# A change to a kernel

A Trainium2 kernel in raw Bass. Each change is traced through the code before it is run; then its result is given, and at the end why.

## The inputs

The reference program's inputs, by name, type and shape:

~~~text
x: float32 [16, 512, 512]
ctx_768: float32 [16, 120, 384]
g_xattn: float32 [1]
g_ffn: float32 [1]
L0_xattn_Wq: float32 [512, 512]
L0_xattn_bq: float32 [512]
L0_xattn_Wk: float32 [384, 512]
L0_xattn_bk: float32 [512]
L0_xattn_Wv: float32 [384, 512]
L0_xattn_bv: float32 [512]
L0_xattn_Wo: float32 [512, 512]
L0_xattn_bo: float32 [512]
L0_ffn_weight_q: int8 [512, 512]
L0_ffn_weight_scale: float32 [512]
L0_ffn_bias: float32 [512]
~~~

## The kernel

This version passes the check below. Parts that the changes do not touch are left out, as marked.

~~~python
from contextlib import ExitStack
import numpy as np
import concourse.bass as bass
from concourse import mybir
ALU = mybir.AluOpType
ACT = mybir.ActivationFunctionType
AX = mybir.AxisListType
F32 = mybir.dt.float32
F32R = mybir.dt.float32r
BF16 = mybir.dt.bfloat16
I8 = mybir.dt.int8
I32 = mybir.dt.int32
P = 128
HEADS = 16
DH = 32
ROWG = P // DH
BANK = 512
QRING = 5
LN_EPS = 1e-5
Q_EPS = 1e-6
Q_MAX = 127.0
MAGIC = 1.5 * 2.0 ** 23
def nth(n, per, k=0):
    return n * per + k + 1
def gated_layer(nc, x, x_t, ctx_t, consts_f32, consts_bf16, consts_pick, g_xattn, g_ffn, wq, bq, wk, bk, wv, bv, wo, bo,
                wq8, w_scale, w_bias, out):
    B, S, D = x.shape
    PAIRS, _, CT, KEYS2 = ctx_t.shape
    KEYS = KEYS2 // 2
    QT = S // P
    DT = D // P
    SCALE = float(DH) ** -0.5
    assert S == BANK and D == BANK and QT == 4 and DT == 4 and HEADS == DT * ROWG and B == 2 * PAIRS and B >= 4
    x_v = x.rearrange("b (t p) d -> b t p d", t=QT)
    out_v = out.rearrange("b (t p) d -> b t p d", t=QT)
    rstd_rows = nc.dram_tensor("rstd_rows", (2, S), F32).ap()
    rstd_v = rstd_rows.rearrange("h (t p) -> h p t", t=QT)
    with ExitStack() as ctx:
        def sb(name, shape, dt=F32):
            return ctx.enter_context(nc.sbuf_tensor(name, shape, dt))
        def ps(name, shape, dt=F32):
            return ctx.enter_context(nc.psum_tensor(name, shape, dt))
        def sem(name):
            return ctx.enter_context(nc.semaphore(name))
# ... lines 45 to 87 left out
        bank_a, bank_b = ps("bank_a", [P, BANK]), ps("bank_b", [P, BANK])
# ... lines 89 to 106 left out
        rows_ready = sem("rows_ready")
        x_stats, x_mean, x_pool = sem("x_stats"), sem("x_mean"), sem("x_pool")
        x_scaled, xt_hi_done, x_split = sem("x_scaled"), sem("xt_hi_done"), sem("x_split")
        ctx_hi_done, ctx_split = sem("ctx_hi_done"), sem("ctx_split")
        k_done, k_hi_done, k_split = sem("k_done"), sem("k_hi_done"), sem("k_split")
        q_done, q_hi_done, q_split = sem("q_done"), sem("q_hi_done"), sem("q_split")
        v_done, v_ready = sem("v_done"), sem("v_ready")
        a_done, max_done, max_split = sem("a_done"), sem("max_done"), sem("max_split")
        max_turned, max_copied = sem("max_turned"), sem("max_copied")
# ... lines 116 to 118 left out
        xb_ready = sem("xb_ready")
        proj_done, x1_ready = sem("proj_done"), sem("x1_ready")
        x1_stats, x1_mean, x1_pool = sem("x1_stats"), sem("x1_mean"), sem("x1_pool")
        cen_ready, amax_done, q_steps = sem("cen_ready"), sem("amax_done"), sem("q_steps")
# ... lines 123 to 132 left out
        REST = 5
        PAIR = 2 * DT
        STRIPS = [slice(r * DH, (r + 1) * DH) for r in range(ROWG)]
        def is_batch(n):
            return 0 <= n < B
        def keys_of(n):
            return slice((n % 2) * KEYS, (n % 2 + 1) * KEYS)
        def key_tiles(n):
            return n // 2, 2 * (n % 2), 2 * (n % 2) + 1
        def ring(n, j):
            return (n * DT + j) % QRING
        def x1_of(n):
            return x1 if n < B - 1 else xt
        def flat(tile):
            return tile[:].rearrange("p c n -> p (c n)")
        @block.sync
        def _(sp):
            def load(landed, dst, src):
                sp.dma_start(dst, src).then_inc(landed, 16)
            def rows(w):
                return w.rearrange("(c p) n -> p c n", p=P)
            def load_x(n, t):
                if n > 1 or t >= 2:
                    sp.wait_ge(x_stats, nth(n, QT, t) - 2)
                load(x_landed[t % 2], x_in[:, t % 2], x_v[n, t])
            def load_xt(n):
                if n > 0:
                    sp.wait_ge(x_split, nth(n - 1, DT, 3))
                load(xt_landed, xt[:], x_t[n])
            def store_rstd(n):
                sp.wait_ge(x_pool, nth(n, 2, 1))
                sp.dma_start(rstd_v[n % 2], ln_rstd[:], allow_slow_non_contiguous=True).then_inc(rstd_stored, 16)
            def load_rstd(n):
                sp.wait_ge(rstd_stored, 16 * (n + 1))
                if n > 0:
                    sp.wait_ge(x_scaled, nth(n - 1, DT, 3))
                load(rstd_landed, rstd_b[:], rstd_rows[n % 2].partition_broadcast(P))
            def load_residual(n, t):
                if n == B - 1:
                    sp.wait_ge(x_split, nth(n, DT, 3))
                elif n > 0:
                    sp.wait_ge(out_stored[t], 16 * n)
                else:
                    sp.wait_ge(wk_lo_done, CT)
                    sp.wait_ge(wq_mean, 1)
                load(r_landed[t] if n < B - 1 else last_landed[t], x1_of(n)[:, t], x_v[n, t])
            def load_ctx(pair):
                if pair > 0:
                    sp.wait_ge(ctx_split, pair)
                load(ctx_landed, ctx_sb[:], ctx_t[pair])
            def store(n, t):
                sp.wait_ge(out_ready, nth(n, QT, t))
                sp.dma_start(out_v[n, t], x1_of(n)[:, t]).then_inc(out_stored[t], 16)
            for t in range(QT):
                load(x0_landed[t], x0_stage[:, t], x_v[0, t])
            load(wq_landed, wq_stage[:], rows(wq))
            load_xt(0)
            load(bq_landed, bq_c[:], bq)
            load(bv_landed, bv_r[:], bv.partition_broadcast(P))
            load_x(1, 0)
            load_x(1, 1)
            store_rstd(0)
            load_rstd(0)
            load(ident_landed, ident_f[:], consts_f32)
            sp.wait_ge(x_stats, nth(0, QT, 3))
            load(wo_landed, wo_stage[:], rows(wo))
            load_x(1, 2)
            load_x(1, 3)
            sp.wait_ge(wq_lo_done, DT)
            load(wv_landed, wv_stage, rows(wv))
            store_rstd(1)
            load_xt(1)
            load_rstd(1)
            load(rest_landed, u_sb[:].bitcast(I32), rows(wq8))
            load(rest_landed, gbo_r[:], bo.partition_broadcast(P))
            load(rest_landed, gws_r[:], w_scale.partition_broadcast(P))
            load(rest_landed, gbias_r[:], w_bias.partition_broadcast(P))
            load(rest_landed, ident_b[:], consts_bf16)
            load_ctx(1)
            load_x(2, 0)
            load_x(2, 1)
            load_x(2, 2)
            load_x(2, 3)
            def step(i):
                e, m, n, f = i - 2, i - 1, i + 2, i + 3
                if is_batch(n):
                    load_xt(n)
                    store_rstd(n)
                if is_batch(e):
                    store(e, 1)
                if is_batch(n):
                    load_rstd(n)
                if is_batch(f):
                    load_x(f, 0)
                    load_x(f, 1)
                if is_batch(m):
                    load_residual(m, 1)
                if is_batch(e):
                    store(e, 2)
                if is_batch(m):
                    load_residual(m, 2)
                if is_batch(f):
                    load_x(f, 2)
                if is_batch(e):
                    store(e, 3)
                if is_batch(n) and n % 2 == 0 and n // 2 + 1 < PAIRS:
                    load_ctx(n // 2 + 1)
                if is_batch(f):
                    load_x(f, 3)
                if is_batch(m):
                    load_residual(m, 3)
                    store(m, 0)
                if i < B - 1:
                    load_residual(i, 0)
            for i in range(0, B):
                if i == B - 1:
                    for t in range(QT):
                        load_residual(i, t)
                step(i)
            for t in range(1, QT):
                store(B - 2, t)
            for t in range(QT):
                store(B - 1, t)
            for t in range(QT):
                sp.wait_ge(out_stored[t], 16 * B)
        @block.tensor
        def _(pe):
            PASSES = 3
            def three(out_ap, stat, mov, first=True, last=True):
                for p, (a, b) in enumerate(((0, 0), (0, 1), (1, 0))):
                    ins = pe.matmul(out_ap, stat[a], mov[b], start=first and p == 0, stop=last and p == PASSES - 1)
                return ins
            def project_q(n, j, bank):
                cols = slice(j * P, (j + 1) * P)
                for c in range(DT):
                    if j == 0:
                        pe.wait_ge(x_split, nth(n, DT, c))
                        if n == 0:
                            pe.wait_ge(wq_lo_done, c + 1)
                    ins = three(bank[:], (wq_hi[:, c, cols], wq_lo[:, c, cols]), (xt_hi[:, c], xt_lo[:, c]),
                                c == 0, c == DT - 1)
                ins.then_inc(q_done, 1)
            def project_k(pair, j, bank):
                pe.wait_ge(ctx_split, pair + 1)
                cols = slice(j * P, (j + 1) * P)
                for c in range(CT):
                    ins = three(bank[:, 0:KEYS2], (wk_hi[:, c, cols], wk_lo[:, c, cols]), (ctx_hi[:, c], ctx_lo[:, c]),
                                c == 0, c == CT - 1)
                ins.then_inc(k_done, 1)
            def project_v(n, bank):
                pe.wait_ge(ctx_split, n // 2 + 1)
                for c in range(CT):
                    ins = three(bank[0:KEYS, :], (ctx_hi[:, c, keys_of(n)], ctx_lo[:, c, keys_of(n)]),
                                (wv_hi[:, c], wv_lo[:, c]), c == 0, c == CT - 1)
                ins.then_inc(v_done, 1)
            def scores_by_query(n, j):
                pe.wait_ge(q_split, nth(n, DT, j))
                pe.wait_ge(k_split, nth(n // 2, DT, j))
                q = (q_hi, q_lo)
                k = (k_hi[n // 2 % 2], k_lo[n // 2 % 2])
                for t in range(QT):
                    for p, (a, b) in enumerate(((0, 0), (1, 0), (0, 1))):
                        for r in range(ROWG):
                            ins = pe.matmul(scores[:, r, t * KEYS:(t + 1) * KEYS],
                                            q[a][STRIPS[r], ring(n, j), t * P:(t + 1) * P],
                                            k[b][STRIPS[r], j, keys_of(n)], start=p == 0, stop=p == PASSES - 1)
                ins.then_inc(a_done, 1)
            def turn_max(n, bank):
                pe.wait_ge(max_split, nth(n, 2, 1))
                for t in range(QT):
                    ins = pe.transpose(bank[:, t * P:(t + 1) * P],
                                       neg_max[:, t * ROWG:(t + 1) * ROWG].rearrange("p r c -> p (r c)").bitcast(F32),
                                       ident_f[:])
                ins.then_inc(max_turned, 1)
            def scores_by_key(i, j):
                q = (q_hi, q_lo)
                k = (k_hi[i // 2 % 2], k_lo[i // 2 % 2])
                for p, (a, b) in enumerate(((0, 0), (0, 1), (1, 0))):
                    for r in range(ROWG):
                        pe.matmul(scores[0:KEYS, r], k[a][STRIPS[r], j, keys_of(i)], q[b][STRIPS[r], ring(i, j)],
                                  start=p == 0, stop=False)
                for r in range(ROWG):
                    rows = slice(r * DH, r * DH + PAIR)
                    ins = pe.matmul(scores[0:KEYS, r], pick[rows, j:j + 1].broadcast_to([PAIR, KEYS]), neg_max_t[rows],
                                    start=False, stop=True)
                ins.then_inc(s_done, 1)
            def attend(i, j):
                pe.wait_ge(p_ready, nth(i, DT, j))
                if i > 0 or j > 0:
                    pe.wait_ge(o_norm, nth(i, DT, j) - 1)
                for r in range(ROWG):
                    h = slice((j * ROWG + r) * DH, (j * ROWG + r + 1) * DH)
                    pe.matmul(pv_ps[STRIPS[r], :], v_sb[i % 3][0:KEYS, h], probs[0:KEYS, r], start=True, stop=True)
                for r in range(ROWG):
                    ins = pe.matmul(sum_ps[STRIPS[r], :], ones_f[0:KEYS, :], probs[0:KEYS, r], start=True, stop=True)
                ins.then_inc(pv_done, 1)
            def project_o(m, t, bank):
                toks = slice(t * P, (t + 1) * P)
                for c in range(DT):
                    ins = three(bank[:], (o_hi[:, c, toks], o_lo[:, c, toks]), (wo_hi[:, c], wo_lo[:, c]),
                                c == 0, c == DT - 1)
                ins.then_inc(proj_done, 1)
            def turn_z(m, h, bank):
                turned = bank[:].bitcast(BF16)
                for t in (2 * h, 2 * h + 1):
                    pe.wait_ge(z_ready, nth(m, QT, t))
                    for c in range(DT):
                        at = (t % 2) * D + c * P
                        ins = pe.transpose(turned[:, at:at + P], z_b[t % 2][:, c * P:(c + 1) * P], ident_b[:])
                ins.then_inc(z_turned, 1)
            def quantised_layer(m, t, bank):
                pe.wait_ge(zt_ready, nth(m, 2, t // 2))
                for c in range(DT):
                    ins = pe.matmul(bank[:], zt[:, t % 2, c], w8_b[:, c], start=c == 0, stop=c == DT - 1)
                ins.then_inc(ffn_done, 1)
            def step(i):
                e, m, b, n = i - 2, i - 1, i + 1, i + 2
                pair, k0, k1 = key_tiles(n)
                pe.wait_ge(max_copied, nth(i, 1))
                scores_by_key(i, 0)
                if is_batch(m):
                    pe.wait_ge(o_split, nth(m, DT, 3))
                    if is_batch(b):
                        pe.wait_ge(q_split, nth(b, DT, 0))
                    else:
                        pe.wait_ge(x1_ready, nth(e, QT, 3))
                    project_o(m, 0, bank_a)
                pe.wait_ge(v_ready, nth(i, 1))
                if is_batch(e):
                    pe.wait_ge(u_ready, nth(e, QT, 1))
                attend(i, 0)
                if is_batch(e):
                    turn_z(e, 1, bank_b)
                if is_batch(b):
                    scores_by_query(b, 0)
                    if is_batch(e):
                        pe.wait_ge(zt_ready, nth(e, 2, 1))
                    project_q(b, 1, bank_b)
                if is_batch(e):
                    pe.wait_ge(x1_ready, nth(m, QT, 0))
                    quantised_layer(e, 2, bank_a)
                if is_batch(b):
                    pe.wait_ge(max_done, nth(b, DT, 0))
                scores_by_key(i, 1)
                if is_batch(e):
                    if is_batch(b):
                        pe.wait_ge(q_split, nth(b, DT, 1))
                    quantised_layer(e, 3, bank_b)
                if is_batch(m):
                    if is_batch(e):
                        pe.wait_ge(u_ready, nth(e, QT, 2))
                    else:
                        pe.wait_ge(x1_ready, nth(m, QT, 0))
                    project_o(m, 1, bank_a)
                attend(i, 1)
                if is_batch(n):
                    if is_batch(e):
                        pe.wait_ge(u_ready, nth(e, QT, 3))
                    else:
                        pe.wait_ge(q_split, nth(b, DT, 1))
                    project_k(pair, k0, bank_b)
                if is_batch(b):
                    scores_by_query(b, 1)
                if is_batch(n):
                    if is_batch(m):
                        pe.wait_ge(x1_ready, nth(m, QT, 1))
                    else:
                        pe.wait_ge(q_split, nth(b, DT, 0))
                    project_k(pair, k1, bank_a)
                if is_batch(b):
                    if is_batch(n):
                        pe.wait_ge(k_split, nth(pair, DT, k0))
                    else:
                        pe.wait_ge(u_ready, nth(e, QT, 3))
                    project_q(b, 2, bank_b)
                if is_batch(b):
                    pe.wait_ge(max_done, nth(b, DT, 1))
                else:
                    pe.wait_ge(p_ready, nth(i, DT, 1))
                scores_by_key(i, 2)
                if is_batch(m):
                    if is_batch(n):
                        pe.wait_ge(k_split, nth(pair, DT, k1))
                    else:
                        pe.wait_ge(x1_ready, nth(m, QT, 1))
                    project_o(m, 2, bank_a)
                attend(i, 2)
                if is_batch(m):
                    if is_batch(b):
                        pe.wait_ge(q_split, nth(b, DT, 2))
                    else:
                        pe.wait_ge(u_ready, nth(e, QT, 3))
                    turn_z(m, 0, bank_b)
                if is_batch(b):
                    scores_by_query(b, 2)
                    if is_batch(m):
                        pe.wait_ge(zt_ready, nth(m, 2, 0))
                    else:
                        pe.wait_ge(q_split, nth(b, DT, 2))
                    project_q(b, 3, bank_b)
                if is_batch(m):
                    pe.wait_ge(x1_ready, nth(m, QT, 2))
                    quantised_layer(m, 0, bank_a)
                if is_batch(b):
                    pe.wait_ge(max_done, nth(b, DT, 2))
                else:
                    pe.wait_ge(p_ready, nth(i, DT, 2))
                scores_by_key(i, 3)
                if is_batch(m):
                    pe.wait_ge(u_ready, nth(m, QT, 0))
                    project_o(m, 3, bank_a)
                attend(i, 3)
                if is_batch(b):
                    scores_by_query(b, 3)
                if is_batch(n):
                    pe.wait_ge(q_split, nth(b, DT, 3))
                    project_v(n, bank_b)
                    if is_batch(m):
                        pe.wait_ge(x1_ready, nth(m, QT, 3))
                    else:
                        pe.wait_ge(k_split, nth(pair, DT, k1))
                    project_q(n, 0, bank_a)
                if is_batch(b):
                    if is_batch(n):
                        pe.wait_ge(v_ready, nth(n, 1))
                    else:
                        pe.wait_ge(q_split, nth(b, DT, 3))
                    turn_max(b, bank_b)
                if is_batch(m):
                    pe.wait_ge(o_norm, nth(i, DT, 3))
                    quantised_layer(m, 1, pv_ps)
            pe.wait_ge(consts_ready, 4)
            pe.wait_ge(wq_landed, 16)
            for c in range(DT):
                ins = pe.matmul(pv_ps[:], mean_of, wq_stage[:, c], start=c == 0, stop=c == DT - 1)
            ins.then_inc(wq_mean, 1)
            pe.wait_ge(wk_lo_done, CT)
            for j in range(DT):
                project_k(0, j, scores[:, j])
            project_q(0, 0, bank_a)
            project_q(0, 1, bank_b)
            scores_by_query(0, 0)
            project_q(0, 2, sum_ps)
            pe.wait_ge(max_done, nth(0, DT, 0))
            scores_by_query(0, 1)
            pe.wait_ge(wq_centred, DT)
            project_q(0, 3, pv_ps)
            pe.wait_ge(max_done, nth(0, DT, 1))
            scores_by_query(0, 2)
            pe.wait_ge(wv_lo_done, CT)
            project_v(0, bank_a)
            pe.wait_ge(q_split, nth(0, DT, 1))
            project_v(1, bank_b)
            pe.wait_ge(max_done, nth(0, DT, 2))
            scores_by_query(0, 3)
            pe.wait_ge(v_ready, nth(0, 1))
            project_q(1, 0, bank_a)
            pe.wait_ge(v_ready, nth(1, 1))
            pe.wait_ge(ident_landed, 16)
            turn_max(0, bank_b)
            pe.wait_ge(pick_ready, 1)
            step(0)
# ... lines 495 to 505 left out
            project_o(m, 2, scores[:, 2])
            pe.wait_ge(x1_ready, nth(e, QT, 3))
            quantised_layer(e, 2, bank_a)
            project_o(m, 3, scores[:, 3])
# ... lines 510 to 521 left out
        def _(act):
            def load(landed, dst, src):
                act.dma_start(dst, src).then_inc(landed, 16)
            def high_x(n, c):
                act.wait_ge(x_scaled, nth(n, DT, c))
                if n > 0:
                    act.wait_ge(q_done, nth(n - 1, DT, 3))
                act.activation(xt_hi[:, c], xt[:, c], ACT.Copy).then_inc(xt_hi_done, 1)
            def high_ctx(pair):
                act.wait_ge(ctx_landed, 16 * (pair + 1))
                if pair > 0:
                    act.wait_ge(v_done, nth(2 * pair - 1, 1))
                act.activation(flat(ctx_hi), flat(ctx_sb), ACT.Copy).then_inc(ctx_hi_done, 1)
            def high_k(pair, j, bank):
                act.wait_ge(k_done, nth(pair, DT, j))
                act.activation(k_hi[pair % 2][:, j], bank[:, 0:KEYS2], ACT.Identity,
                               bias=bk_c[:, j:j + 1]).then_inc(k_hi_done, 1)
            def high_q(n, j, bank):
                act.wait_ge(q_done, nth(n, DT, j))
                act.activation(q_hi[:, ring(n, j)], bank[:], ACT.Identity, bias=bq_c[:, j:j + 1]).then_inc(q_hi_done, 1)
            def copy_max(n, bank):
                act.wait_ge(max_turned, nth(n, 1))
                act.activation(neg_max_t[:], bank[:], ACT.Copy).then_inc(max_copied, 1)
            def exponentials(i, j):
                act.wait_ge(s_done, nth(i, DT, j))
                if i > 0 or j > 0:
                    act.wait_ge(pv_done, nth(i, DT, j) - 1)
                act.activation(probs[0:KEYS], scores[0:KEYS], ACT.Exp, scale=SCALE).then_inc(p_ready, 1)
            def log_sums(i, j):
                act.wait_ge(pv_done, nth(i, DT, j))
                if i > 0 or j > 0:
                    act.wait_ge(o_norm, nth(i, DT, j) - 1)
                act.activation(inv_sum[:], sum_ps[:], ACT.Ln).then_inc(log_done, 1)
            def invert_sums(i, j):
                act.wait_ge(log_done, nth(i, DT, j))
                act.activation(inv_sum[:], inv_sum[:], ACT.Exp, scale=-1.0).then_inc(inv_ready, 1)
            def high_o(i, j):
                act.wait_ge(o_norm, nth(i, DT, j))
                if i > 0:
                    act.wait_ge(proj_done, nth(i - 1, QT, 3))
                act.activation(o_hi[:, j], on[:, j], ACT.Copy).then_inc(o_hi_done, 1)
            def centre(m, t):
                act.wait_ge(x1_mean, nth(m, QT, t))
                if m > 0 or t >= 2:
                    act.wait_ge(z_ready, nth(m, QT, t) - 2)
                act.activation(cen[t % 2][:], x1_of(m)[:, t], ACT.Identity, scale=-1.0,
                               bias=x1_mv[:, t, 0:1]).then_inc(cen_ready, 1)
            def integers(m, t):
                act.wait_ge(scaled, nth(m, QT, t))
                if m > 0 or t >= 2:
                    act.wait_ge(z_turned, nth(m, 2, t // 2) - 1)
                act.activation(z_b[t % 2][:], cen[t % 2][:], ACT.Copy, bias=-MAGIC).then_inc(z_ready, 1)
            def copy_zt(m, h, bank):
                act.wait_ge(z_turned, nth(m, 2, h))
                if m > 0 or h > 0:
                    act.wait_ge(ffn_done, nth(m, QT, 2 * h) - 1)
                act.activation(zt[:].rearrange("p t c s -> p (t c s)"), bank[:].bitcast(BF16), ACT.Copy).then_inc(zt_ready, 1)
            def step(i):
                e, m, b, n = i - 2, i - 1, i + 1, i + 2
                pair, k0, k1 = key_tiles(n)
                exponentials(i, 0)
                if is_batch(n) and n % 2 == 0:
                    high_ctx(n // 2)
                if is_batch(m):
                    centre(m, 0)
                log_sums(i, 0)
                if is_batch(e):
                    copy_zt(e, 1, bank_b)
                invert_sums(i, 0)
                if is_batch(b):
                    high_q(b, 1, bank_b)
                exponentials(i, 1)
                if is_batch(m):
                    centre(m, 1)
                log_sums(i, 1)
                invert_sums(i, 1)
                if is_batch(n):
                    high_k(pair, k0, bank_b)
                    high_k(pair, k1, bank_a)
                if is_batch(m):
                    integers(m, 0)
                    integers(m, 1)
                if is_batch(b):
                    high_q(b, 2, bank_b)
                exponentials(i, 2)
                if is_batch(m):
                    centre(m, 2)
                log_sums(i, 2)
                if is_batch(m):
                    copy_zt(m, 0, bank_b)
                invert_sums(i, 2)
                if is_batch(b):
                    high_q(b, 3, bank_b)
                if is_batch(n):
                    for c in range(DT):
                        high_x(n, c)
                exponentials(i, 3)
                high_o(i, 0)
                high_o(i, 1)
                if is_batch(m):
                    centre(m, 3)
                log_sums(i, 3)
                invert_sums(i, 3)
                high_o(i, 2)
                high_o(i, 3)
                if is_batch(m):
                    integers(m, 2)
                    integers(m, 3)
                if is_batch(n):
                    high_q(n, 0, bank_a)
                if is_batch(b):
                    copy_max(b, bank_b)
            load(gates_landed, gates[:, 0:1], g_xattn.partition_broadcast(P))
            load(gates_landed, gates[:, 1:2], g_ffn.partition_broadcast(P))
            load(wk_landed, wk_stage, wk.rearrange("(c p) n -> p c n", p=P))
            load(ctx_landed, ctx_sb[:], ctx_t[0])
            load(bk_landed, bk_c[:], bk)
            load(picks_landed, picks[:], consts_pick)
            act.wait_ge(gates_landed, 32)
            act.activation(gates[:], gates[:], ACT.Tanh).then_inc(gates_ready, 1)
            act.preload_act_table_set("natural_log_exp_and_others")
            act.wait_ge(wk_landed, 16)
            for c in range(CT):
                act.activation(wk_hi[:, c], wk_stage[:, c], ACT.Copy).then_inc(wk_hi_done, 1)
            high_ctx(0)
            for c in range(DT):
                act.wait_ge(wq_centred, c + 1)
                act.activation(wq_hi[:, c], wq_stage[:, c], ACT.Copy).then_inc(wq_hi_done, 1)
            act.wait_ge(bk_landed, 16)
            for j in range(DT):
                high_k(0, j, scores[:, j])
            act.wait_ge(picks_landed, 16)
            act.activation(pick[:], picks[:], ACT.Copy).then_inc(pick_ready, 1)
            for c in range(DT):
                high_x(0, c)
            act.wait_ge(bq_landed, 16)
            high_q(0, 0, bank_a)
            high_q(0, 1, bank_b)
            high_q(0, 2, sum_ps)
            act.wait_ge(wv_landed, 16)
            for c in range(CT):
                act.activation(wv_hi[:, c], wv_stage[:, c], ACT.Copy).then_inc(wv_hi_done, 1)
            high_q(0, 3, pv_ps)
            for c in range(DT):
                high_x(1, c)
            act.wait_ge(wo_gated, 1)
            act.activation(flat(wo_hi), flat(wo_stage), ACT.Copy).then_inc(wo_hi_done, 1)
            high_q(1, 0, bank_a)
            copy_max(0, bank_b)
            act.wait_ge(wv_lo_done, CT)
            for i in range(0, B):
                if i == 1:
                    act.wait_ge(wo_lo_done, 1)
                step(i)
            e, m = B - 2, B - 1
            centre(m, 0)
            copy_zt(e, 1, bank_b)
            centre(m, 1)
            integers(m, 0)
            integers(m, 1)
            centre(m, 2)
            copy_zt(m, 0, bank_b)
            centre(m, 3)
            integers(m, 2)
            integers(m, 3)
            copy_zt(m, 1, scores[:, 0])
        @block.vector
        def _(dve):
            def x_statistics(n, t):
                if n == 0:
                    dve.wait_ge(x0_landed[t], 16)
                    tile = x0_stage[:, t]
                else:
                    dve.wait_ge(x_landed[t % 2], 16 * (2 * (n - 1) + t // 2 + 1))
                    tile = x_in[:, t % 2]
                dve.bn_stats(ln_stats[:, t], tile).then_inc(x_stats, 1)
                dve.wait_ge(x_stats, nth(n, QT, t))
                dve.bn_aggr(ln_mv[:, t], ln_stats[:, t]).then_inc(x_mean, 1)
            def low_x(n, c):
                dve.wait_ge(xt_hi_done, nth(n, DT, c))
                dve.tensor_tensor(xt_lo[:, c], xt[:, c], xt_hi[:, c].bitcast(F32), ALU.subtract).then_inc(x_split, 1)
            def low_ctx(pair):
                dve.wait_ge(ctx_hi_done, pair + 1)
                dve.tensor_tensor(flat(ctx_lo), flat(ctx_sb), flat(ctx_hi).bitcast(F32), ALU.subtract).then_inc(ctx_split, 1)
            def low_k(pair, j, bank):
                dve.wait_ge(k_hi_done, nth(pair, DT, j))
                dve.scalar_tensor_tensor(out=k_lo[pair % 2][:, j], in0=bank[:, 0:KEYS2], scalar=bk_c[:, j:j + 1],
                                         in1=k_hi[pair % 2][:, j].bitcast(F32), op0=ALU.add,
                                         op1=ALU.subtract).then_inc(k_split, 1)
            def low_q(n, j, bank):
                dve.wait_ge(q_hi_done, nth(n, DT, j))
                dve.scalar_tensor_tensor(out=q_lo[:, ring(n, j)], in0=bank[:], scalar=bq_c[:, j:j + 1],
                                         in1=q_hi[:, ring(n, j)].bitcast(F32), op0=ALU.add,
                                         op1=ALU.subtract).then_inc(q_split, 1)
            def bias_v(n, bank):
                dve.wait_ge(v_done, nth(n, 1))
                dve.tensor_tensor(v_sb[n % 3][0:KEYS], bank[0:KEYS], bv_r[0:KEYS], ALU.add).then_inc(v_ready, 1)
            def maxima(n, j):
                if j == 0 and n > 0:
                    dve.wait_ge(max_split, nth(n - 1, 2, 1))
                dve.wait_ge(a_done, nth(n, DT, j))
                dve.tensor_reduce(row_max[:].rearrange("p (t r) j -> p r t j", r=ROWG)[:, :, :, j],
                                  scores[:, :, 0:QT * KEYS].rearrange("p r (t k) -> p r t k", t=QT),
                                  AX.X, ALU.max).then_inc(max_done, 1)
            def split_max(n):
                dve.wait_ge(max_done, nth(n, DT, 3))
                dve.tensor_scalar(neg_max[:, :, 0:DT], row_max[:], -1.0, None, ALU.mult).then_inc(max_split, 1)
                dve.wait_ge(max_split, nth(n, 2, 0))
                dve.scalar_tensor_tensor(out=neg_max[:, :, DT:PAIR], in0=row_max[:], scalar=-1.0,
                                         in1=neg_max[:, :, 0:DT].bitcast(F32), op0=ALU.mult,
                                         op1=ALU.subtract).then_inc(max_split, 1)
            def normalise_o(i, j):
                dve.wait_ge(inv_ready, nth(i, DT, j))
                if i > 0:
                    dve.wait_ge(o_split, nth(i - 1, DT, j))
                dve.tensor_tensor(on[:, j], pv_ps[:], inv_sum[:], ALU.mult).then_inc(o_norm, 1)
            def residual(m, t, bank):
                dve.wait_ge(proj_done, nth(m, QT, t))
                dve.wait_ge(xb_ready, nth(m, QT, t))
                dve.tensor_tensor(x1_of(m)[:, t], bank[:], x1_of(m)[:, t], ALU.add).then_inc(x1_ready, 1)
            def x1_statistics(m, t):
                dve.wait_ge(x1_ready, nth(m, QT, t))
                dve.bn_stats(x1_stat[:, t], x1_of(m)[:, t]).then_inc(x1_stats, 1)
                dve.wait_ge(x1_stats, nth(m, QT, t))
                dve.bn_aggr(x1_mv[:, t], x1_stat[:, t]).then_inc(x1_mean, 1)
            def quant_max(m, t):
                dve.wait_ge(cen_ready, nth(m, QT, t))
                dve.tensor_reduce(q_amax[:, t:t + 1], cen[t % 2][:], AX.X, ALU.max,
                                  apply_absolute_value=True).then_inc(amax_done, 1)
            def quant_factors(m, h):
                two = slice(2 * h, 2 * h + 2)
                dve.wait_ge(amax_done, nth(m, QT, 2 * h + 1))
                dve.wait_ge(x1_pool, nth(m, 4, 2 * h + 1))
                dve.tensor_tensor(q_top[:, two], q_amax[:, two], x1_rstd[:, two], ALU.mult).then_inc(q_steps, 1)
                dve.wait_ge(q_steps, nth(m, 8, 4 * h))
                dve.tensor_scalar(q_xs[:, two], q_top[:, two], Q_EPS, 1.0 / Q_MAX, ALU.max,
                                  ALU.mult).then_inc(q_steps, 1)
                dve.wait_ge(q_steps, nth(m, 8, 4 * h + 1))
                dve.reciprocal(q_rec[:, two], q_xs[:, two]).then_inc(q_steps, 1)
                dve.wait_ge(q_steps, nth(m, 8, 4 * h + 2))
                dve.scalar_tensor_tensor(out=q_mul[:, two], in0=q_rec[:, two], scalar=-1.0, in1=x1_rstd[:, two],
                                         op0=ALU.mult, op1=ALU.mult).then_inc(q_steps, 1)
            def quant_round(m, t):
                dve.wait_ge(q_steps, nth(m, 8, 4 * (t // 2) + 3))
                dve.tensor_scalar(cen[t % 2][:], cen[t % 2][:], q_mul[:, t:t + 1], MAGIC, ALU.mult,
                                  ALU.add).then_inc(scaled, 1)
            def dequantise(m, t, bank):
                dve.wait_ge(ffn_done, nth(m, QT, t))
                if m > 0 or t > 0:
                    dve.wait_ge(out_ready, nth(m, QT, t) - 1)
                dve.scalar_tensor_tensor(out=u_sb[:], in0=bank[:], scalar=q_xs[:, t:t + 1], in1=gws_r[:],
                                         op0=ALU.mult, op1=ALU.mult).then_inc(u_ready, 1)
            def step(i):
                e, m, b, n, f = i - 2, i - 1, i + 1, i + 2, i + 3
                pair, k0, k1 = key_tiles(n)
                if is_batch(b):
                    low_q(b, 0, bank_a)
                if is_batch(e):
                    dequantise(e, 1, pv_ps)
                if is_batch(n) and n % 2 == 0:
                    low_ctx(n // 2)
                if is_batch(f):
                    x_statistics(f, 0)
                if is_batch(m):
                    residual(m, 0, bank_a)
                    x1_statistics(m, 0)
                if is_batch(b):
                    maxima(b, 0)
                normalise_o(i, 0)
                if is_batch(b):
                    low_q(b, 1, bank_b)
                if is_batch(e):
                    dequantise(e, 2, bank_a)
                if is_batch(f):
                    x_statistics(f, 1)
                if is_batch(e):
                    dequantise(e, 3, bank_b)
                if is_batch(m):
                    residual(m, 1, bank_a)
                    x1_statistics(m, 1)
                    quant_max(m, 0)
                    quant_max(m, 1)
                    quant_factors(m, 0)
                if is_batch(n):
                    low_k(pair, k0, bank_b)
                if is_batch(b):
                    maxima(b, 1)
                if is_batch(n):
                    low_k(pair, k1, bank_a)
                normalise_o(i, 1)
                if is_batch(m):
                    quant_round(m, 0)
                    quant_round(m, 1)
                if is_batch(b):
                    low_q(b, 2, bank_b)
                if is_batch(f):
                    x_statistics(f, 2)
                if is_batch(m):
                    residual(m, 2, bank_a)
                    x1_statistics(m, 2)
                    quant_max(m, 2)
                if is_batch(b):
                    maxima(b, 2)
                normalise_o(i, 2)
                if is_batch(b):
                    low_q(b, 3, bank_b)
                if is_batch(m):
                    dequantise(m, 0, bank_a)
                if is_batch(n):
                    for c in range(DT):
                        low_x(n, c)
                if is_batch(f):
                    x_statistics(f, 3)
                if is_batch(m):
                    residual(m, 3, bank_a)
                    x1_statistics(m, 3)
                    quant_max(m, 3)
                if is_batch(b):
                    maxima(b, 3)
                    split_max(b)
                normalise_o(i, 3)
                if is_batch(n):
                    bias_v(n, bank_b)
                if is_batch(m):
                    quant_factors(m, 1)
                    quant_round(m, 2)
                    quant_round(m, 3)
            dve.memset(half_neg[:], -0.5).then_inc(consts_ready, 1)
            dve.memset(mean_of, 1.0 / D).then_inc(consts_ready, 1)
            dve.memset(ones_f[:], 1.0).then_inc(consts_ready, 1)
            dve.memset(neg_max[:].bitcast(F32), 0.0).then_inc(consts_ready, 1)
            for t in range(QT):
                x_statistics(0, t)
            low_ctx(0)
            dve.wait_ge(wq_mean, 1)
            for c in range(DT):
                dve.tensor_tensor(wq_stage[:, c], wq_stage[:, c], pv_ps[:], ALU.subtract).then_inc(wq_centred, 1)
            for c in range(DT):
                dve.wait_ge(wq_hi_done, c + 1)
                dve.tensor_tensor(wq_lo[:, c], wq_stage[:, c], wq_hi[:, c].bitcast(F32), ALU.subtract).then_inc(wq_lo_done, 1)
            dve.wait_ge(bk_landed, 16)
            for j in range(DT):
                low_k(0, j, scores[:, j])
            for c in range(DT):
                low_x(0, c)
            for t in range(QT):
                x_statistics(1, t)
            dve.wait_ge(bq_landed, 16)
            low_q(0, 0, bank_a)
            low_q(0, 1, bank_b)
            maxima(0, 0)
            low_q(0, 2, sum_ps)
            dve.wait_ge(gates_ready, 1)
            dve.wait_ge(wo_landed, 16)
            dve.tensor_scalar(flat(wo_stage), flat(wo_stage), gates[:, 0:1], None, ALU.mult).then_inc(wo_gated, 1)
            maxima(0, 1)
            low_q(0, 3, pv_ps)
            for c in range(DT):
                low_x(1, c)
            maxima(0, 2)
            dve.wait_ge(bv_landed, 16)
            bias_v(0, bank_a)
            bias_v(1, bank_b)
            for t in range(QT):
                x_statistics(2, t)
            maxima(0, 3)
            split_max(0)
            dve.wait_ge(rest_landed, 16 * REST)
            dve.tensor_scalar(gbo_r[:], gbo_r[:], gates[:, 0:1], None, ALU.mult)
            dve.tensor_scalar(gws_r[:], gws_r[:], gates[:, 1:2], None, ALU.mult)
            dve.tensor_scalar(gbias_r[:], gbias_r[:], gates[:, 1:2], None, ALU.mult)
            dve.tensor_copy(flat(w8_b), w8_stage).then_inc(rows_ready, 1)
            dve.wait_ge(rows_ready, 1)
            dve.wait_ge(wo_lo_done, 1)
            for i in range(0, B):
                step(i)
            e, m = B - 2, B - 1
            dequantise(e, 1, pv_ps)
            residual(m, 0, scores[:, 0])
            x1_statistics(m, 0)
            residual(m, 1, scores[:, 1])
            x1_statistics(m, 1)
            quant_max(m, 0)
            dequantise(e, 2, bank_a)
            quant_max(m, 1)
            residual(m, 2, scores[:, 2])
            x1_statistics(m, 2)
            quant_factors(m, 0)
            quant_round(m, 0)
            quant_round(m, 1)
            dequantise(e, 3, sum_ps)
            residual(m, 3, scores[:, 3])
            x1_statistics(m, 3)
            quant_max(m, 2)
            quant_max(m, 3)
            quant_factors(m, 1)
            quant_round(m, 2)
            quant_round(m, 3)
            dequantise(m, 0, bank_a)
            dequantise(m, 1, pv_ps)
            dequantise(m, 2, bank_a)
            dequantise(m, 3, sum_ps)
        @block.gpsimd
        def _(pool):
            def x_rstds(n):
                pool.wait_ge(x_mean, nth(n, QT, 3))
                if n > 0:
                    pool.wait_ge(rstd_stored, 16 * n)
                pool.tensor_scalar(ln_var[:], ln_mv[:, :, 1], LN_EPS, 1.0, ALU.add, ALU.mult).then_inc(x_pool, 1)
                pool.wait_ge(x_pool, nth(n, 2, 0))
                pool.tensor_tensor(ln_rstd[:], ln_var[:], half_neg[:], ALU.pow).then_inc(x_pool, 1)
            def scale_x(n, c):
                pool.wait_ge(rstd_landed, 16 * (n + 1))
                pool.wait_ge(xt_landed, 16 * (n + 1))
                pool.tensor_tensor(xt[:, c], xt[:, c], rstd_b[:], ALU.mult).then_inc(x_scaled, 1)
            def x1_rstds(m, h):
                two = slice(2 * h, 2 * h + 2)
                pool.wait_ge(x1_mean, nth(m, QT, 2 * h + 1))
                pool.tensor_scalar(x1_var[:, two], x1_mv[:, two, 1], LN_EPS, 1.0, ALU.add, ALU.mult).then_inc(x1_pool, 1)
                pool.wait_ge(x1_pool, nth(m, 4, 2 * h))
                pool.tensor_tensor(x1_rstd[:, two], x1_var[:, two], half_neg[:, two], ALU.pow).then_inc(x1_pool, 1)
            def bias_x(n, t):
                if n < B - 1:
                    pool.wait_ge(r_landed[t], 16 * (n + 1))
                else:
                    pool.wait_ge(last_landed[t], 16)
                pool.tensor_tensor(x1_of(n)[:, t], x1_of(n)[:, t], gbo_r[:], ALU.add).then_inc(xb_ready, 1)
            def low_o(i, j):
                pool.wait_ge(o_hi_done, nth(i, DT, j))
                pool.tensor_tensor(o_lo[:, j], on[:, j], o_hi[:, j].bitcast(F32), ALU.subtract).then_inc(o_split, 1)
            def bias_x1(m, t):
                pool.wait_ge(cen_ready, nth(m, QT, t))
                pool.tensor_tensor(x1_of(m)[:, t], x1_of(m)[:, t], gbias_r[:], ALU.add).then_inc(x1b_ready, 1)
            def add_out(m, t):
                pool.wait_ge(x1b_ready, nth(m, QT, t))
                pool.wait_ge(u_ready, nth(m, QT, t))
                pool.tensor_tensor(x1_of(m)[:, t], x1_of(m)[:, t], u_sb[:], ALU.add).then_inc(out_ready, 1)
            def step(i):
                e, m, n, f = i - 2, i - 1, i + 2, i + 3
                if is_batch(e):
                    add_out(e, 1)
                if is_batch(n):
                    scale_x(n, 0)
                    scale_x(n, 1)
                if is_batch(m):
                    bias_x1(m, 0)
                    bias_x(m, 1)
                if is_batch(e):
                    add_out(e, 2)
                    add_out(e, 3)
                if is_batch(m):
                    x1_rstds(m, 0)
                    bias_x1(m, 1)
                    bias_x(m, 2)
                if is_batch(n):
                    scale_x(n, 2)
                    scale_x(n, 3)
                if is_batch(m):
                    bias_x(m, 3)
                    bias_x1(m, 2)
                    add_out(m, 0)
                low_o(i, 0)
                low_o(i, 1)
                if is_batch(m):
                    x1_rstds(m, 1)
                low_o(i, 2)
                if is_batch(m):
                    bias_x1(m, 3)
                if is_batch(f):
                    x_rstds(f)
                low_o(i, 3)
                if i < B - 1:
                    bias_x(i, 0)
                else:
                    for t in range(QT):
                        bias_x(i, t)
# ... lines 998 to 1028 left out
def kernel(x, ctx_768, g_xattn, g_ffn, L0_xattn_Wq, L0_xattn_bq, L0_xattn_Wk, L0_xattn_bk, L0_xattn_Wv, L0_xattn_bv,
# ... lines 1030 to 1033 left out
    def c(a):
        return np.ascontiguousarray(a)
    x, ctx_768 = np.asarray(x), np.asarray(ctx_768)
    B, KEYS, DC = ctx_768.shape
    DT = x.shape[2] // P
    ctx_t = c(ctx_768.reshape(B // 2, 2, KEYS, DC // P, P).transpose(0, 4, 3, 1, 2).reshape(B // 2, P, DC // P, 2 * KEYS))
    x_t = c(x.reshape(B, x.shape[1], DT, P).transpose(0, 3, 2, 1))
    def columns(v):
        return c(np.asarray(v).reshape(-1, P).T)
    arrays = dict(
        x=c(x), x_t=x_t, ctx_t=ctx_t, consts_f32=np.eye(P, dtype=np.float32), consts_bf16=np.eye(P, dtype=ml_dtypes.bfloat16),
        consts_pick=np.tile(np.eye(DT, dtype=np.float32), (P // DT, 1)),
# ... lines 1046 to 1050 left out
    aps = {n: nc.dram_tensor(f"in_{n}", a.shape, mybir.dt.from_np(a.dtype), kind="ExternalInput").ap()
           for n, a in arrays.items()}
    aps["out"] = nc.dram_tensor("out_x", x.shape, F32, kind="ExternalOutput").ap()
# ... lines 1054 to 1057 left out
~~~

## The check

Each version is built for the chip and then run in the instruction-level simulator with its race detector on. The run must end, and the outputs must be finite and agree with the reference within bounds. A version can fail by a data race, a semaphore race, a deadlock, NaN or inf, wrong values, a read of memory that it has not written, or a refusal by the build. The simulator fills memory that was never written with NaN and refuses most reads of bytes that still belong to an earlier tile.

## Change 1, to the kernel above

~~~diff
--- before.py
+++ after.py
@@ -215,16 +215,16 @@
             load_x(2, 3)
             def step(i):
                 e, m, n, f = i - 2, i - 1, i + 2, i + 3
-                if is_batch(n):
-                    load_xt(n)
-                    store_rstd(n)
-                if is_batch(e):
-                    store(e, 1)
-                if is_batch(n):
-                    load_rstd(n)
                 if is_batch(f):
                     load_x(f, 0)
                     load_x(f, 1)
+                if is_batch(n):
+                    store_rstd(n)
+                    load_xt(n)
+                if is_batch(e):
+                    store(e, 1)
+                if is_batch(n):
+                    load_rstd(n)
                 if is_batch(m):
                     load_residual(m, 1)
                 if is_batch(e):
@@ -352,10 +352,6 @@
                 scores_by_key(i, 0)
                 if is_batch(m):
                     pe.wait_ge(o_split, nth(m, DT, 3))
-                    if is_batch(b):
-                        pe.wait_ge(q_split, nth(b, DT, 0))
-                    else:
-                        pe.wait_ge(x1_ready, nth(e, QT, 3))
                     project_o(m, 0, bank_a)
                 pe.wait_ge(v_ready, nth(i, 1))
                 if is_batch(e):
@@ -445,19 +441,19 @@
                 if is_batch(b):
                     scores_by_query(b, 3)
                 if is_batch(n):
-                    pe.wait_ge(q_split, nth(b, DT, 3))
-                    project_v(n, bank_b)
                     if is_batch(m):
                         pe.wait_ge(x1_ready, nth(m, QT, 3))
                     else:
                         pe.wait_ge(k_split, nth(pair, DT, k1))
                     project_q(n, 0, bank_a)
+                    pe.wait_ge(q_split, nth(b, DT, 3))
+                    project_v(n, bank_b)
                 if is_batch(b):
                     if is_batch(n):
-                        pe.wait_ge(v_ready, nth(n, 1))
+                        pe.wait_ge(q_split, nth(n, DT, 0))
                     else:
-                        pe.wait_ge(q_split, nth(b, DT, 3))
-                    turn_max(b, bank_b)
+                        pe.wait_ge(x1_ready, nth(m, QT, 3))
+                    turn_max(b, bank_a)
                 if is_batch(m):
                     pe.wait_ge(o_norm, nth(i, DT, 3))
                     quantised_layer(m, 1, pv_ps)
@@ -582,11 +578,11 @@
                 exponentials(i, 0)
                 if is_batch(n) and n % 2 == 0:
                     high_ctx(n // 2)
+                if is_batch(e):
+                    copy_zt(e, 1, bank_b)
                 if is_batch(m):
                     centre(m, 0)
                 log_sums(i, 0)
-                if is_batch(e):
-                    copy_zt(e, 1, bank_b)
                 invert_sums(i, 0)
                 if is_batch(b):
                     high_q(b, 1, bank_b)
@@ -605,10 +601,9 @@
                     high_q(b, 2, bank_b)
                 exponentials(i, 2)
                 if is_batch(m):
+                    copy_zt(m, 0, bank_b)
                     centre(m, 2)
                 log_sums(i, 2)
-                if is_batch(m):
-                    copy_zt(m, 0, bank_b)
                 invert_sums(i, 2)
                 if is_batch(b):
                     high_q(b, 3, bank_b)
@@ -623,14 +618,14 @@
                 log_sums(i, 3)
                 invert_sums(i, 3)
                 high_o(i, 2)
+                if is_batch(n):
+                    high_q(n, 0, bank_a)
                 high_o(i, 3)
+                if is_batch(b):
+                    copy_max(b, bank_a)
                 if is_batch(m):
                     integers(m, 2)
                     integers(m, 3)
-                if is_batch(n):
-                    high_q(n, 0, bank_a)
-                if is_batch(b):
-                    copy_max(b, bank_b)
             load(gates_landed, gates[:, 0:1], g_xattn.partition_broadcast(P))
             load(gates_landed, gates[:, 1:2], g_ffn.partition_broadcast(P))
             load(wk_landed, wk_stage, wk.rearrange("(c p) n -> p c n", p=P))
@@ -696,6 +691,8 @@
                     tile = x_in[:, t % 2]
                 dve.bn_stats(ln_stats[:, t], tile).then_inc(x_stats, 1)
                 dve.wait_ge(x_stats, nth(n, QT, t))
+                if n > 0 and t == 0:
+                    dve.wait_ge(x_pool, nth(n - 1, 2, 0))
                 dve.bn_aggr(ln_mv[:, t], ln_stats[:, t]).then_inc(x_mean, 1)
             def low_x(n, c):
                 dve.wait_ge(xt_hi_done, nth(n, DT, c))
@@ -774,8 +771,6 @@
             def step(i):
                 e, m, b, n, f = i - 2, i - 1, i + 1, i + 2, i + 3
                 pair, k0, k1 = key_tiles(n)
-                if is_batch(b):
-                    low_q(b, 0, bank_a)
                 if is_batch(e):
                     dequantise(e, 1, pv_ps)
                 if is_batch(n) and n % 2 == 0:
@@ -839,6 +834,8 @@
                 if is_batch(b):
                     maxima(b, 3)
                     split_max(b)
+                if is_batch(n):
+                    low_q(n, 0, bank_a)
                 normalise_o(i, 3)
                 if is_batch(n):
                     bias_v(n, bank_b)
@@ -886,6 +883,7 @@
                 x_statistics(2, t)
             maxima(0, 3)
             split_max(0)
+            low_q(1, 0, bank_a)
             dve.wait_ge(rest_landed, 16 * REST)
             dve.tensor_scalar(gbo_r[:], gbo_r[:], gates[:, 0:1], None, ALU.mult)
             dve.tensor_scalar(gws_r[:], gws_r[:], gates[:, 1:2], None, ALU.mult)
~~~

### Trace

1. The diff, hunk by hunk.
- SP step: `load_x(f,0/1)` (x_in, waits x_stats) moves to the top; `store_rstd(n)` now precedes `load_xt(n)`.
- PE step head: the waits on q_split(b,0) / x1_ready(e,3) before `project_o(m, 0, bank_a)` are removed.
- PE tail: `project_q(n,0,bank_a)` comes before `project_v(n,bank_b)`; `turn_max` moves to bank_a, waiting on q_split(n,0) or x1_ready(m,3).
- ACT: `copy_zt(e,1)` and `copy_zt(m,0)` (zt, bank_b) move before `centre`; `high_q(n,0)` moves after `high_o(i,2)`; `copy_max(b)` reads bank_a and runs before `integers(m,2/3)`.
- DVE `x_statistics`: new wait x_pool nth(n-1,2,0) before `bn_aggr` into ln_mv[:,0].
- DVE: `low_q(b,0)` at the head of step i becomes `low_q(n,0)` before `normalise_o(i,3)`; the prologue gains `low_q(1,0,bank_a)`.

2. Counts. Increments per semaphore keep their order. q_done: step i gives (b,1),(b,2),(b,3),(n,0), as before. q_split: prologue (0,0..3)=1..4, new (1,0)=5, step 0 gives (1,1..3)=6..8 and (2,0)=9. nth(2,4,0)=9 agrees. Step B-2 has no n, so the total ends at 4B. No operand changes memory type; bank_a and bank_b are both [128,512] fp32 PSUM.

3. bank_a at the head of step i. Is `project_o(m,0,bank_a)` still guarded? The first PE line is `pe.wait_ge(max_copied, nth(i, 1))`. For i≥1, `copy_max(i, bank_a)` is the last reader of bank_a, after `turn_max(i)`, which waited q_split(i+1,0) or x1_ready(i-2,3). Step 0 has no m; its first bank_a write, `project_k(pair,k1,bank_a)`, waits q_split nth(1,4,0)=5, given by the prologue `low_q(1,0)`. At i=B-1, turn_max(B-1) in step B-2 waited x1_ready(B-3,3), the removed wait's value. Closed.

4. PE tail, banks. `project_q(n,0,bank_a)` waits x1_ready(m,3), the reader of project_o(m,3); at i=0 k_split(k1). `turn_max(b,bank_a)` waits q_split(n,0), after both high_q and low_q read the bank. bank_b: `project_v` waits q_split(b,3). Its reader `bias_v(n)` was earlier awaited by v_ready(n) before turn_max; that wait is gone. The next bank_b write is `turn_z(e,1)` or `project_q(b,1)` in step i+1. `pe.wait_ge(v_ready, nth(i,1))` there covers only batch i+1, not i+2. Step 1 (no e): project_q(2,1,bank_b) follows `scores_by_query(2,0)`, which waits q_split(2,0), given before `bias_v(2)` in DVE step 0. Another link is needed.

5. Links before `project_q(2,1,bank_b)` in PE step 1. `attend(1,0)` waits p_ready(1,0) and o_norm nth(1,4,0)-1=4, that is normalise_o(0,3), which in DVE step 0 directly precedes `bias_v(2,bank_b)`. So o_norm=4 does not cover it. `project_o(0,0)` waits o_split(0,3): Pool low_o(0,3) ← ACT high_o(0,3) ← o_norm 4; again not bias_v. `pe.wait_ge(v_ready, nth(1,1))`=2 is from the prologue. `max_copied` nth(1,1)=2: copy_max(1) ← turn_max(1) ← max_split (split_max(1)) and q_split(2,0), both before bias_v(2) on DVE. `u_ready` is skipped, as e=-1. scores_by_query(2,0) waits k_split nth(1,4,0)=5, from low_k in step 0, early. project_q with j=1 has no x_split wait; zt_ready is skipped as e is not a batch.

6. Indirect paths through ACT. p_ready(1,0) comes from `exponentials(1,0)`, first in ACT step 1. Earlier ACT waits in step 0: o_norm up to 4 (high_o(0,3)), q_done(2,0), max_turned(1); `integers` is skipped as m=-1. Between steps: `act.wait_ge(wo_lo_done, 1)` at i==1; its producer is in left-out lines, but DVE waits for it before step 0, so it precedes bias_v(2). No ACT wait reaches a DVE instruction at or after `bias_v(2)`. Between `step(0)` and step 1 on PE are left-out lines 495 to 505 (partly left out: kernel).

7. The conflict. `bias_v(2, bank_b)` reads `bank[0:KEYS]` after `dve.wait_ge(v_done, nth(2,1))`. PE then writes `bank[:]` of bank_b in project_q(2,1) with start=True, with no v_ready≥3 wait or later DVE signal between. In the passing code turn_max(1,bank_b) waited v_ready nth(2,1)=3, and max_copied carried it on. The write-after-read on bank_b is unordered; the Trainium skill page "PSUM — Partial Sum Buffer" states that two engines on one bank × quadrant at once collide and that banks must be guarded by semaphore. Timing will usually let bias_v finish first, yet no semaphore edge orders it.

8. Middle trips. Step i≥2: `pe.wait_ge(u_ready, nth(e,QT,1))` precedes turn_z(e,1,bank_b); dequantise(e,1) is first in DVE step i, after bias_v(i+1) in queue order, and turn_z also waits z_ready(e,2) ← scaled ← quant_round after bias_v. Those signals come from later DVE instructions, so the gap is specific to step 1.

9. Deadlock in the tail. PE: attend(i,3), scores_by_query(b,3), project_q(n,0), project_v, turn_max waits q_split(n,0), then waits o_norm(i,3). DVE: residual(m,3), maxima(b,3), split_max, low_q(n,0) needs q_hi_done(n,0). ACT: log_sums(i,3), invert_sums, high_o(i,2) (o_norm(i,2), earlier on DVE), high_q(n,0) needs q_done(n,0) ← x_split(n) from low_x, earlier. Then normalise_o(i,3), high_o(i,3), copy_max. No cycle. Prologue: low_q(1,0) needs high_q(1,0), after wo_gated, which is earlier on DVE.

10. q ring. ring(n,0)=(4i+8)%5 equals ring(i,3)=(4i+3)%5. high_q(n,0) overwrites the slot read by scores_by_key(i,3); q_done(n,0) comes from a later matmul, and the Trainium skill page "TensorE: Matmul & The Clock Gate" states matmuls complete in program order. low_q follows q_hi_done. Ordered.

11. copy_zt moves. copy_zt(e,1) waits z_turned(e,1), after attend(i,0), which needs p_ready(i,0), already given; `centre(m,0)` behind it needs only DVE residual(m,0). copy_zt(m,0) needs turn_z(m,0) ← q_split(b,2), after high_q(b,2), earlier on ACT. Its ffn_done wait protects zt. No stall.

12. SP and the new DVE wait. Step 0: load_x(3,0) waits x_stats nth(3,4,0)-2=11, from prologue x_statistics(2,2). The wait x_pool nth(2,2,0)=5 needs x_rstds(2), in the left-out Pool prologue; for later f, x_rstds(f-1) runs in Pool step i-1 and needs rstd_stored(f-2), issued in SP step i-1. store_rstd(n) before load_xt(n) has independent waits. neg_max_t overwrite by copy_max follows max_turned, after scores_by_key(i,3).

13. Weighing. Counts agree and no cycle appears in the printed lines. The one open fault is the missing order between `bias_v(2, bank_b)` in DVE step 0 and `project_q(2, 1, bank_b)` in PE step 1, present on every schedule as a missing edge. The race detector is expected to report it as a data race on PSUM bank_b.

Verdict before the run: it fails with a data race (chance of passing: 14 in 100).

### Result

The version failed with a data race.

~~~text
PsumBankConflict: PSUM bank conflict (core 0): PE WRITE(bank_b) and the earlier DVE READ(bank_b) both use PSUM bank 7, partitions 0-31, and nothing orders them: the earlier instruction is DVE instruction #97 and engine PE is only synchronized with DVE instructions through #96.
Prior Instruction I-10448 : DVE TensorTensor wait:S[v_done]>=3 out=[dt.float32@v_sb2_set:[[512, 120], [1, 512]]] in=[dt.float32@bank_b_set:[[512, 120], [1, 512]], dt.float32@bv_r_set:[[512, 120], [1, 512]]] op=AluOpType.add  update:S[v_ready]++1
Current Instruction I-1427 :  PE Matmult out=[dt.float32@bank_b_set:[[512, 128], [1, 512]]] in=[dt.float32r@xt_hi_set:[[2048, 128], [1, 512]], dt.float32r@wq_hi_set+128:[[2048, 128], [1, 128]]] start_tensor_calc=True stop_tensor_calc=False tile_size=(128, 128) tile_position=(0, 0) 
~~~

## Trying a fix

Steps 4 to 7 of the trace found this fault: DVE #97, the add with `wait:S[v_done]>=3`, is `bias_v(2, bank_b)`, and I-1427, writing all 128 partitions, is `project_q(2, 1, bank_b)`. PE must know v_ready 3 there; the other bank_b handovers printed have their waits.

~~~diff
--- before.py
+++ after.py
@@ -364,4 +364,6 @@
                     if is_batch(e):
                         pe.wait_ge(zt_ready, nth(e, 2, 1))
+                    else:
+                        pe.wait_ge(v_ready, nth(b, 1))
                     project_q(b, 1, bank_b)
                 if is_batch(e):
~~~

In step 1 the new wait asks for v_ready 3, which `bias_v(2)` itself gives at the end of DVE step 0; nothing before it there needs PE step 1, so no cycle arises. In step 0 it asks for 2, given in the prologue. From step 2 on, u_ready of `dequantise(e, 1)` already covers the earlier `bias_v`. No count changes. The remaining risk is a second fault, hidden so far, in later steps or in the left-out tail. Chance of passing: 88 in 100.

The patched version passed the check.

The run confirms that the added wait orders `bias_v(2, bank_b)` before `project_q(2, 1, bank_b)`, and that no second fault stops the patched version in this check; it was not run on a chip. The patch cures the fault: the wait counts the increment of the reading instruction itself. It keeps every line of the change, and gives up only the freedom of PE step 1 to write bank_b before that read. In step 0 the new wait holds nothing back, because PE already waited for v_ready 2 before `turn_max(0, bank_b)` in its prologue.

## Why change 1 failed

The Trainium skill, "PSUM — Partial Sum Buffer", gives the rule: two engines on one bank × quadrant at once collide, and colliding reads return wrong data.

Before the change, `pe.wait_ge(v_ready, nth(n, 1))` ahead of `turn_max(b, bank_b)` held back every later PE write of the bank.

A chip would be harmed whenever the matmul overtakes or overlaps the read; how often was not run.

The trace in hindsight. Steps 5 to 7 decided it: each PE wait in step 1 ahead of `project_q(2, 1, bank_b)` (v_ready 2, max_copied 2, o_split 4, p_ready 5, o_norm 4, k_split 5, q_split 9) traces back to no DVE instruction at or after `bias_v(2)`.

One statement is false: step 11 says that `centre(m,0)` needs only DVE `residual(m,0)`. It waits on x1_mean, raised by `x1_statistics(m, 0)`, and for m > 0 also on z_ready from the earlier `integers(m-1, 2)`. The conclusion of no stall still holds.

Step 6 left open whether the left-out PE lines after `step(0)` add an order; the failing run shows that they do not. Step 7's remark that timing usually lets `bias_v` finish first is a guess, not run. Step 12 rested on the left-out Pool prologue for x_pool = 5; the patched version keeps that wait and ends, so it is met. The trace named no second fault, and the run of the patched version showed none.

To carry over. When a matmul moves to another PSUM bank and its wait is replaced, check whether the old wait also guarded later writers of the first bank. Test this on the early trips, where `is_batch` guards skip the waits that cover the middle trips.
